# A change to a kernel

A Trainium2 kernel in raw Bass. Each change is traced through the code before it is run; then its result is given, and at the end why.

## The inputs

The reference program's inputs, by name, type and shape:

~~~text
L0_attn_a_x: float32 [4, 1024, 128]
L0_attn_a_Wq: float32 [128, 128]
L0_attn_a_Wk: float32 [128, 128]
L0_attn_a_Wv: float32 [128, 128]
L0_attn_a_Wo: float32 [128, 128]
L0_attn_b_Wq: float32 [128, 128]
L0_attn_b_bq: float32 [128]
L0_attn_b_Wk: float32 [128, 128]
L0_attn_b_bk: float32 [128]
L0_attn_b_Wv: float32 [128, 128]
L0_attn_b_bv: float32 [128]
L0_attn_b_Wa: float32 [16, 128]
L0_attn_b_ba: float32 [16]
L0_attn_b_Wb: float32 [16, 128]
L0_attn_b_bb: float32 [16]
L0_attn_b_conv_q: float32 [128, 1, 4]
L0_attn_b_conv_k: float32 [128, 1, 4]
L0_attn_b_conv_v: float32 [128, 1, 4]
L0_attn_b_Wo: float32 [128, 128]
L0_attn_b_bo: float32 [128]
L0_ffn_gate_w: float32 [128, 8]
L0_ffn_w1: float32 [8, 128, 256]
L0_ffn_w2: float32 [8, 256, 128]
L0_ffn_w3: float32 [8, 128, 256]
~~~

## The kernel

This version passes the check below. Parts that the changes do not touch are left out, as marked.

~~~python
from contextlib import ExitStack
import concourse.bass as bass
from concourse import mybir
F32 = mybir.dt.float32
BF16 = mybir.dt.bfloat16
ALU = mybir.AluOpType
ACT = mybir.ActivationFunctionType
AX = mybir.AxisListType
P = 128
H = 16
D = P // H
B = 4
S = 1024
N = B * S
NT = N // P
TB = S // P
CH = 512
NC_ = N // CH
CT = CH // P
LN_EPS = 1e-5
L2_EPS = 1e-6
NPART = 3
K1 = D + 1
R_ALL = NPART * NPART * K1
R_MAX = 96
R_END = R_MAX + NPART
GH = 4
NQ = H // GH
E, F = 8, 256
VW = D + 1
# ... lines 31 to 44 left out
class Mem:
    def __init__(self, nc, ctx, phase):
        self.nc, self.ctx, self.phase, self.used = nc, ctx, phase, []
    def sb(self, name, shape, dt=F32):
        return self.ctx.enter_context(self.nc.sbuf_tensor(f"{self.phase}_{name}", shape, dt))
# ... lines 50 to 60 left out
    def clear(self):
        numbers = sorted(s.num for s in self.used)
        with self.nc.Block() as block:
            @block.sync
            def _(sp):
                first = last = numbers[0]
                for n in numbers[1:] + [-1]:
                    if n == last + 1:
                        last = n
                        continue
                    sp.sem_clear(range(first, last + 1))
                    first = last = n
def load_and_turn_weights(nc, g, ins):
    with ExitStack() as ctx:
# ... lines 75 to 83 left out
        s_x = m.sems("x_loaded", B)
# ... lines 85 to 93 left out
        def _(sp):
# ... lines 95 to 97 left out
            for i in range(B):
                sp.dma_start(g.x[:, i * TB:(i + 1) * TB, :], xd[:, i * TB:(i + 1) * TB, :]).then_inc(s_x[i], 16)
# ... lines 100 to 128 left out
        def _(pe):
            pe.wait_ge(s_id, 1)
            pe.wait_ge(s_w, 16 * 10)
            for i in range(8):
                mm = pe.transpose(turned_ps[i // 4][:, (i % 4) * P:(i % 4 + 1) * P], raw[:, i, :], g.ident[:, :])
            mm.then_inc(s_turned, 1)
            pe.transpose(gates_ps[:, 0:48], gates[:, :], g.ident[0:48, 0:48]).then_inc(s_turned, 1)
        @block.vector
        def _(dve):
# ... lines 138 to 143 left out
            chain.done(dve.tensor_reduce(headsum[:, :, :], qk, AX.X, ALU.add))
            chain.done(dve.tensor_scalar(headmean[:, :, :], headsum[:, :, :], 1.0 / D, None, ALU.mult))
            chain.done(dve.tensor_tensor(g.wT[:, 0:2, :].rearrange("p w (d h) -> p w h d", h=H), qk,
                                         headmean[:, :, :].unsqueeze(3).to_broadcast([P, 2, H, D]), ALU.subtract))
            for b in range(B):
                dve.wait_ge(s_x[b], 16)
                for t in range(TB):
                    bn_stats_of(nc, g, b * TB + t)
            dve.tensor_scalar(g.wT[:, 0, :], g.wT[:, 0, :], 1.0 / D, None, ALU.mult)
def bn_stats_of(nc, g, tile):
    if isinstance(tile, int):
        return nc.vector.bn_stats(g.stats[:, tile, :], g.x[:, tile, :])
    one = bass.ds(tile, 1)
    return nc.vector.bn_stats(g.stats[:, one, :].rearrange("p o s -> p (o s)"),
                              g.x[:, one, :].rearrange("p o c -> p (o c)"))
def layer_norm_scales(nc, g, phase):
    with ExitStack() as ctx:
# ... lines 161 to 174 left out
        def _(dve):
# ... lines 176 to 178 left out
            dve.tensor_tensor(msum[:, :], stats[:, :, 1], stats[:, :, 4], ALU.add)
            chain.done(dve.tensor_tensor(mdiff[:, :], stats[:, :, 1], stats[:, :, 4], ALU.subtract))
            dve.tensor_tensor(m2[:, :], stats[:, :, 2], stats[:, :, 5], ALU.add)
            chain.done(dve.scalar_tensor_tensor(out=var[:, :], in0=mdiff[:, :], scalar=0.25 * P,
                                                in1=mdiff[:, :], op0=ALU.mult, op1=ALU.mult))
            dve.tensor_tensor(var[:, :], var[:, :], m2[:, :], ALU.add).then_inc(s_var, 1)
# ... lines 185 to 187 left out
            dve.scalar_tensor_tensor(out=g.nmr[:, :], in0=msum[:, :], scalar=-0.5, in1=g.rstd[:, :],
                                     op0=ALU.mult, op1=ALU.mult)
# ... lines 190 to 194 left out
def project_qkv(nc, g, scr):
    with ExitStack() as ctx:
        m = Mem(nc, ctx, "qkv")
        xn = m.sb("xn", [P, 2, CT, P])
# ... lines 199 to 229 left out
        def _(pool):
            pool.memset(g.v1[:, :, :, D:VW], 1.0).then_inc(s_ones, 1)
            n = 1
            for op in (*g.q_op, *g.k_op):
# ... lines 234 to 236 left out
            for op in g.k_op:
# ... lines 238 to 241 left out
        def _(act):
            def body(i):
                for p in range(2):
                    wait_used(act, s_turn[p], i)
                    for t in range(CT):
                        tile = (2 * i + p) * CT + t
                        ins = act.activation(xn[:, p, t, :], g.x[:, bass.ds(tile, 1), :], ACT.Identity,
                                             bias=g.nmr[:, bass.ds(tile, 1)], scale=g.rstd[:, bass.ds(tile, 1)])
                    ins.then_inc(s_xn[p], 1)
                    wait_used(act, s_out[p], 16 * NDMA * i)
                    for w in range(2):
# ... lines 253 to 255 left out
                        act.activation(parts[w][:, p, 0, :], ps_qk[w][p][:, :], ACT.Copy).then_inc(s_p1[w][p], 1)
                    for w in range(2):
                        act.wait_ge(s_r[w][p], i + 1)
                        act.activation(parts[w][:, p, 1, :], rest[w][:, p, :], ACT.Copy).then_inc(s_p2[w][p], 1)
                    act.wait_ge(s_var[p], i + 1)
                    act.activation(vparts[:, p, 0, :], ps_var[0:48, :], ACT.Copy).then_inc(s_v1[p], 1)
                    act.wait_ge(s_vr[p], i + 1)
                    act.activation(vparts[:, p, 1, :], vrest[:, p, :], ACT.Copy).then_inc(s_v2[p], 1)
            repeat(act, NC_ // 2, body)
        @block.tensor
        def _(pe):
            def body(i):
                for p in range(2):
                    pe.wait_ge(s_xn[p], i + 1)
                    wait_used(pe, s_xnT[1 - p], i + p)
                    for t in range(CT):
                        mm = pe.transpose(ps_x[:, t * P:(t + 1) * P], xn[:, p, t, :], g.ident[:, :])
                    mm.then_inc(s_turn[p], 1)
# ... lines 274 to 279 left out
                    for t in range(CT):
                        mm = pe.matmul(ps_v[:, t * P:(t + 1) * P], xnT[:, p, t * P:(t + 1) * P], g.wT[:, 2, :],
                                       start=True, stop=True)
                    mm.then_inc(s_v[p], 1)
                    wait_used(pe, s_vr[1 - p], i + p)
                    for w in range(2):
                        pe.wait_ge(s_sq[w][p], i + 1)
                        mm = pe.matmul(ps_var[0:48, :], g.varsel[:, w, :], square[w][:, p, :],
                                       start=(w == 0), stop=(w == 1))
                    mm.then_inc(s_var[p], 1)
            repeat(pe, NC_ // 2, body)
        @block.vector
        def _(dve):
            dve.wait_ge(s_ones, 1)
            def body(i):
                for p in range(2):
# ... lines 296 to 303 left out
                    for t in range(CT):
                        ins = dve.tensor_copy(g.v1[:, bass.ds((2 * i + p) * CT + t, 1), :, 0:D],
# ... lines 306 to 317 left out
            repeat(dve, NC_ // 2, body)
        @block.sync
        def _(sp):
            def body(i):
                for p in range(2):
                    at = (2 * i + p) * CH
                    for w in range(2):
                        sp.wait_ge(s_p3[w][p], i + 1)
                        sp.dma_start(scr.terms[w][:, 0:D, :, bass.ds(at, CH)].rearrange("i d h t -> (d h) i t"),
                                     parts[w][:, p, :, :]).then_inc(s_out[p], 16)
                    sp.wait_ge(s_v3[p], i + 1)
                    for w in range(2):
                        sp.dma_start(scr.terms[w][:, D, :, bass.ds(at, CH)].rearrange("i h t -> h i t"),
                                     vparts[32 * w:32 * w + H, p, :, :]).then_inc(s_out[p], 16)
            repeat(sp, NC_ // 2, body)
# ... lines 333 to 344 stand in the diff
        nm_rest = m.sb("nm_rest", [STEPS, P])
        nm_parts = m.sb("nm_parts", [STEPS, 2, NPART, P], BF16)
        acc_sb = m.sb("acc_sb", [P, 2, CH])
        rsum = m.sb("rsum", [P, 2, CT, GH])
        ps_max = m.ps("ps_max", [P, 2, S])
        ps_prob = m.ps("ps_prob", [P, 2, CH])
        ps_acc = m.ps("ps_acc", [P, CH])
        ps_misc = m.ps("ps_misc", [P, CH])
        comb = ps_misc[:, P:P + CT * GH * VW].rearrange("p (t g r) -> p t g r", t=CT, g=GH)
        s_clear = m.sem("cleared")
        s_load = m.sems("loaded", NQ)
        s_scored = m.sem("scored")
        s_maxed = m.sem("maxed")
        s_nmT = m.sem("negmax_turned")
        s_nmch = m.sem("negmax_chain")
# ... lines 360 to 362 left out
        s_exp = m.sem("exped")
        s_vq = m.sem("v_staged")
        s_pv = m.sem("pv")
        s_acc = m.sem("acc_copied")
        s_comb = m.sem("combined")
        s_rsum = m.sem("rsum")
        s_misc = m.sem("misc_read")
        last_b = B - 1
        def batches(eng, body):
            body(0, True, False)
            with eng.Fori(1, last_b) as b:
                body(b, False, False)
            body(last_b, False, True)
        def prev(b, s):
            return (b, s - 1) if s else (b - 1, NQ - 1)
        def nxt(b, s, k):
            return (b, s + k) if s + k < NQ else (b + 1, s + k - NQ)
        block = m.block()
        @block.gpsimd
        def _(pool):
            pool.memset(vq[:, :, :, :], 0.0).then_inc(s_clear, 1)
            pool.wait_ge(s_clear, 1)
            def body(b, first, last):
                for s in range(NQ):
# ... lines 387 to 393 stand in the diff
            batches(pool, body)
        @block.sync
        def _(sp):
            def load(b, s):
                heads = slice(s * GH, (s + 1) * GH)
                tok = bass.ds(b * S, S)
                for i in range(NPART):
                    row = i * NPART * K1
                    sp.dma_start(k_op[s][row:row + NPART * K1, :, :],
                                 scr.terms[1][:, :, heads, tok].rearrange("j d h t -> (j d) h t")
                                 ).then_inc(s_load[s], 16)
                    for j in range(NPART):
                        sp.dma_start(q_op[s][row + j * K1:row + (j + 1) * K1, :, :],
                                     scr.terms[0][i, :, heads, tok]).then_inc(s_load[s], 16)
            def max_rows(u, s):
                sp.wait_ge(s_nmp, u + 1)
                for i in range(NPART):
                    sp.dma_start(q_op[s][R_MAX + i:R_MAX + i + 1, :, :].rearrange("o g t -> o (g t)"),
                                 nm_parts[:, s % 2, i, :]).then_inc(s_nmrow, 16)
            for s in range(NQ):
                load(0, s)
            max_rows(0, 0)
            def body(b, first, last):
                for s in range(NQ):
                    if not (last and s == NQ - 1):
                        max_rows(NQ * b + s + 1, (s + 1) % NQ)
                    if not last:
                        sp.wait_ge(s_prob, 2 * STEPS * (NQ * b + s + 1))
                        load(b + 1, s)
            batches(sp, body)
# ... lines 424 to 441 stand in the diff
                if j == 0:
                    pe.wait_ge(s_nmrow, 16 * NPART * (u + 1))
                if not (isinstance(b, int) and b == 0 and s == 0 and j < 2):
                    pe.wait_ge(s_exp, 2 * STEPS * u + j - 1)
# ... lines 446 to 466 stand in the diff
                                   g.ident[:, :].rearrange("p (g r) -> p g r", g=GH)[:, :, 0:VW],
                                   start=True, stop=True)
                mm.then_inc(s_comb, 1)
            def turn_max(b, s):
                u = NQ * b + s
                pe.wait_ge(s_maxed, STEPS * (u + 1))
                if not (isinstance(b, int) and b == 0 and s == 0):
# ... lines 474 to 505 stand in the diff
            def body(b, first, last):
                for s in range(NQ):
# ... lines 508 to 522 stand in the diff
                u = NQ * b + s
                dve.wait_ge(s_nmT, u + 1)
                if not (isinstance(b, int) and b == 0 and s < 2):
                    dve.wait_ge(s_nmrow, 16 * NPART * (u - 1))
                chain = Count(dve, s_nmch, 4 * u)
                rows, rest, parts = nm_rows[:, :], nm_rest[:, :], nm_parts[:, s % 2]
                ins = dve.tensor_copy(rows, ps_misc[0:STEPS, 0:P])
                ins.then_inc(s_misc, 1)
                dve.wait_ge(s_misc, 1 if isinstance(u, int) and u == 0 else 3 * u)
                chain.done(dve.tensor_copy(parts[:, 0, :], rows))
                chain.done(dve.tensor_tensor(rest, rows, parts[:, 0, :], ALU.subtract))
# ... lines 534 to 545 stand in the diff
                dve.reciprocal(rsum[:, half, :, :], comb[:, :, :, D]).then_inc(s_rsum, 1)
                dve.wait_ge(s_rsum, 2 * u + half + 1)
                for t in range(CT):
                    tile = b * TB + half * CT + t
                    out = g.o[:, bass.ds(tile, 1), s * GH * D:(s + 1) * GH * D].rearrange(
                        "p o (g d) -> p (o g) d", g=GH)
                    ins = dve.tensor_tensor(out, comb[:, t, :, 0:D],
                                            rsum[:, half, t, :].unsqueeze(2).to_broadcast([P, GH, D]), ALU.mult)
                ins.then_inc(s_misc, 1)
            for a in range(STEPS):
                reduce_max(0, 0, a)
            split_max(0, 0)
            for a in range(LEAD):
                reduce_max(0, 1, a)
            def body(b, first, last):
                for s in range(NQ):
                    for i in range(STEPS):
                        a = i + LEAD
# ... lines 564 to 581 stand in the diff
        m = Mem(nc, ctx, "oproj")
        stage = m.sb("stage", [P, 2, CT, P])
        oT = m.sb("oT", [P, 2, CH])
        ps_t = [m.ps(f"ps_t{p}", [P, CH]) for p in range(2)]
        ps_y = [m.ps(f"ps_y{p}", [P, CH]) for p in range(2)]
        s_st = m.sems("staged", 2)
        s_turn = m.sems("turned", 2)
        s_oT = m.sems("oT", 2)
        s_y = m.sems("y", 2)
        s_add = m.sems("added", 2)
        block = m.block()
        @block.scalar
        def _(act):
            def body(i):
                for p in range(2):
                    wait_used(act, s_turn[p], i)
                    act.activation(stage[:, p, :, :], g.o[:, bass.ds((2 * i + p) * CT, CT), :],
                                   ACT.Copy).then_inc(s_st[p], 1)
            repeat(act, NC_ // 2, body)
        @block.tensor
        def _(pe):
            def body(i):
                for p in range(2):
                    pe.wait_ge(s_st[p], i + 1)
                    wait_used(pe, s_oT[p], i)
                    for t in range(CT):
                        mm = pe.transpose(ps_t[p][:, t * P:(t + 1) * P], stage[:, p, t, :], g.ident[:, :])
                    mm.then_inc(s_turn[p], 1)
                    pe.wait_ge(s_oT[p], i + 1)
                    wait_used(pe, s_add[p], i)
                    for t in range(CT):
                        mm = pe.matmul(ps_y[p][:, t * P:(t + 1) * P], oT[:, p, t * P:(t + 1) * P],
                                       g.wT[:, 3, :], start=True, stop=True)
                    mm.then_inc(s_y[p], 1)
            repeat(pe, NC_ // 2, body)
        @block.vector
        def _(dve):
            def body(i):
                for p in range(2):
                    dve.wait_ge(s_turn[p], i + 1)
                    wait_used(dve, s_y[p], i)
                    dve.tensor_copy(oT[:, p, :], ps_t[p][:, :]).then_inc(s_oT[p], 1)
                for p in range(2):
                    dve.wait_ge(s_y[p], i + 1)
                    xc = g.x[:, bass.ds((2 * i + p) * CT, CT), :]
                    dve.tensor_tensor(xc, xc, ps_y[p][:, :].rearrange("p (t c) -> p t c", t=CT),
                                      ALU.add).then_inc(s_add[p], 1)
                    dve.wait_ge(s_add[p], i + 1)
                    for t in range(CT):
                        bn_stats_of(nc, g, (2 * i + p) * CT + t)
            repeat(dve, NC_ // 2, body)
def normalise_and_turn(nc, g, phase, xnT, logits=None):
    with ExitStack() as ctx:
        m = Mem(nc, ctx, phase)
        xn = m.sb("xn", [P, 2, CT, P])
        xnc = m.sb("xnc", [P, 2, CH])
        ps_t = [m.ps(f"ps_t{p}", [P, CH]) for p in range(2)]
        ps_l = [m.ps(f"ps_l{p}", [P, CT, E]) for p in range(2)]
# ... lines 640 to 647 left out
        def _(act):
            def body(i):
                for p in range(2):
                    wait_used(act, s_turn[p], i)
                    for t in range(CT):
                        tile = (2 * i + p) * CT + t
                        ins = act.activation(xn[:, p, t, :], g.x[:, bass.ds(tile, 1), :], ACT.Identity,
                                             bias=g.nmr[:, bass.ds(tile, 1)], scale=g.rstd[:, bass.ds(tile, 1)])
                    ins.then_inc(s_xn[p], 1)
                for p in range(2):
                    act.wait_ge(s_xnc[p], i + 1)
                    act.activation(xnT[:, bass.ds((2 * i + p) * CH, CH)], xnc[:, p, :],
                                   ACT.Copy).then_inc(s_copy[p], 1)
            repeat(act, NC_ // 2, body)
        @block.tensor
        def _(pe):
            def body(i):
                for p in range(2):
                    pe.wait_ge(s_xn[p], i + 1)
                    wait_used(pe, s_xnc[p], i)
                    for t in range(CT):
                        mm = pe.transpose(ps_t[p][:, t * P:(t + 1) * P], xn[:, p, t, :], g.ident[:, :])
                    mm.then_inc(s_turn[p], 1)
                if logits is None:
                    return
                for p in range(2):
                    pe.wait_ge(s_xnc[p], i + 1)
                    wait_used(pe, s_lout[p], i)
                    for t in range(CT):
                        mm = pe.matmul(ps_l[p][:, t, :], xnc[:, p, t * P:(t + 1) * P], g.gate_w[:, :],
                                       start=True, stop=True)
                    mm.then_inc(s_log[p], 1)
            repeat(pe, NC_ // 2, body)
        @block.vector
        def _(dve):
            def body(i):
# ... lines 684 to 691 left out
                for p in range(2):
                    dve.wait_ge(s_log[p], i + 1)
                    dve.tensor_copy(logits[:, bass.ds((2 * i + p) * CT, CT), :], ps_l[p][:, :, :]
                                    ).then_inc(s_lout[p], 1)
            repeat(dve, NC_ // 2, body)
def route_top2(nc, g, phase, logits, route):
    with ExitStack() as ctx:
# ... lines 699 to 718 left out
        def _(dve):
# ... lines 720 to 722 left out
            for i, src in enumerate((logits, left)):
                chain.done(dve.tensor_reduce(best[:, i, :], src[:, :, :], AX.X, ALU.max))
                chain.done(dve.tensor_tensor(at[:, :, :], src[:, :, :], wide(best[:, i, :]), ALU.is_equal))
                chain.done(dve.tensor_tensor(at[:, :, :], at[:, :, :], ranks, ALU.mult))
                chain.done(dve.tensor_reduce(index[:, i, :], at[:, :, :], AX.X, ALU.max))
                chain.done(dve.tensor_tensor(hot[i][:, :, :], wide(index[:, i, :]), ranks, ALU.is_equal))
                if i == 0:
                    chain.done(dve.scalar_tensor_tensor(out=left[:, :, :], in0=hot[0][:, :, :], scalar=-3e38,
                                                        in1=logits[:, :, :], op0=ALU.mult, op1=ALU.add))
# ... lines 732 to 734 left out
            chain.done(dve.tensor_tensor(hot[0][:, :, :], hot[0][:, :, :], wide(weight[:, 0, :]), ALU.mult))
            chain.done(dve.tensor_tensor(hot[1][:, :, :], hot[1][:, :, :], wide(weight[:, 1, :]), ALU.mult))
            dve.tensor_tensor(route[:, :, :], hot[0][:, :, :], hot[1][:, :, :], ALU.add)
# ... lines 738 to 741 left out
def moe(nc, g, ins, phase, xnT, route, norm_next):
    with ExitStack() as ctx:
# ... lines 744 to 752 left out
        ps_y = [m.ps(f"ps_y{i}", [P, CT, P]) for i in range(2)]
# ... lines 754 to 759 left out
        s_y = m.sem("y")
        s_add = m.sem("added")
# ... lines 762 to 769 left out
        def _(pe):
            def hidden(c, e):
                k = c * E + e
                for i in range(MF):
                    for w, ps, s, read in ((w1, ps_1, s_1, s_silu), (w3, ps_3, s_3, s_h)):
                        wait_used(pe, read, MF * (k - 1) + i + 1)
                        pe.matmul(ps[i][:, :], w[:, e, i * P:(i + 1) * P], xnT[:, bass.ds(c * CH, CH)],
                                  start=True, stop=True).then_inc(s, 1)
            def down(c, e):
                k = c * E + e
                wait_used(pe, s_add, k - 1)
                pe.wait_ge(s_h, MF * (k + 1))
                for t in range(CT):
                    for i in range(MF):
                        mm = pe.matmul(ps_y[e % 2][:, t, :], hT[:, e % 2, i, t * P:(t + 1) * P],
                                       w2[:, e, i, :], start=(i == 0), stop=(i == MF - 1))
                mm.then_inc(s_y, 1)
            pe.wait_ge(s_w13, 16 * 2 * E)
            pe.wait_ge(s_w2, 16 * E)
            def body(c):
                for e in range(E):
# ... lines 791 to 793 left out
                    elif not (isinstance(c, int) and c == 0):
# ... lines 795 to 808 left out
        def _(dve):
            def product(c, e):
                k = c * E + e
                wait_used(dve, s_y, k - 1)
                for i in range(MF):
# ... lines 814 to 816 left out
                    dve.tensor_tensor(hT[:, e % 2, i, :], gate[:, i, :], ps_3[i][:, :], ALU.mult).then_inc(s_h, 1)
            def add(c, e):
                k = c * E + e
                dve.wait_ge(s_y, k + 1)
                wait_used(dve, s_add, k)
                for t in range(CT):
                    xt = g.x[:, bass.ds(c * CT + t, 1), :].rearrange("p o c -> p (o c)")
                    ins = dve.scalar_tensor_tensor(
                        out=xt, in0=ps_y[e % 2][:, t, :],
                        scalar=route[:, bass.ds(c * CT + t, 1), e:e + 1].rearrange("p o c -> p (o c)"),
                        in1=xt, op0=ALU.mult, op1=ALU.add)
                ins.then_inc(s_add, 1)
            def stats_of_chunk(c):
                dve.wait_ge(s_add, E * (c + 1))
                for t in range(CT):
                    bn_stats_of(nc, g, c * CT + t)
            def body(c):
                for e in range(E):
                    product(c, e)
                    if e:
                        add(c, e - 1)
                    elif not (isinstance(c, int) and c == 0):
                        add(c - 1, E - 1)
# ... lines 840 to 842 left out
            add(NC_ - 1, E - 1)
# ... lines 844 to 889 left out
def project_conv(nc, g, scr, xnT, sumsq):
    with ExitStack() as ctx:
# ... lines 892 to 903 left out
        s_y = m.sems("y", 3)
# ... lines 905 to 911 left out
        def _(pool):
            pool.memset(u[:, :, 0:LEFT], 0.0).then_inc(s_pad, 1)
            pool.wait_ge(s_pad, 1)
            pool.memset(u[:, :, LEFT + S:], 0.0).then_inc(s_pad, 1)
        @block.tensor
        def _(pe):
            def body(b):
                for w in range(3):
                    wait_used(pe, s_u[w], b)
                    for i in range(HB):
                        mm = pe.matmul(ps[w][i][:, :], g.wT[:, 4 + w, :],
                                       xnT[:, bass.ds(b * S + i * CH, CH)], start=True, stop=True)
                    mm.then_inc(s_mm[w], 1)
                wait_used(pe, s_ss, b)
                for w in range(2):
                    pe.wait_ge(s_sq[w], b + 1)
                    for t in range(TB):
                        mm = pe.matmul(ps_s[:, w, t:t + 1], sq[:, w, t * P:(t + 1) * P], g.ones[:, 0:1],
                                       start=True, stop=True)
                mm.then_inc(s_sum, 1)
            repeat(pe, B, body)
        @block.scalar
        def _(act):
            act.wait_ge(s_pad, 2)
            def body(b):
                for w in range(3):
                    act.wait_ge(s_mm[w], b + 1)
                    wait_used(act, s_y[w], b)
# ... lines 940 to 943 left out
                for w in range(3):
                    act.wait_ge(s_y[w], b + 1)
# ... lines 946 to 953 left out
        def _(dve):
            def body(b):
                for w in range(3):
# ... lines 957 to 960 left out
                    for j in range(1, K):
                        ins = dve.scalar_tensor_tensor(out=y[:, w, :], in0=u[:, w, j:j + S],
                                                       scalar=g.conv[:, w, j:j + 1], in1=y[:, w, :],
                                                       op0=ALU.mult, op1=ALU.add)
                        if j < K - 1:
                            taps.done(ins)
                    ins.then_inc(s_y[w], 1)
                dve.wait_ge(s_sum, b + 1)
                dve.tensor_copy(sumsq[:, :, bass.ds(b * TB, TB)], ps_s[:, :, :]).then_inc(s_ss, 1)
            repeat(dve, B, body)
        @block.sync
        def _(sp):
            def body(b):
                for w in range(3):
                    sp.wait_ge(s_z[w], b + 1)
                    sp.dma_start(scr.qkv[w][:, bass.ds(b * S, S)], z[:, w, :]).then_inc(s_out[w], 16)
            repeat(sp, B, body)
            for w in range(3):
                sp.wait_ge(s_out[w], 16 * B)
def l2_norms(nc, g, scr, sumsq, q_scale):
    with ExitStack() as ctx:
# ... lines 982 to 996 left out
        def _(dve):
            chain = Count(dve, s_chain)
            dve.wait_ge(s_norm, 1)
            chain.done(dve.tensor_scalar(norm[:, :, :], norm[:, :, :], L2_EPS, None, ALU.add))
            chain.done(dve.reciprocal(inv[:, :, :], norm[:, :, :]))
            dve.tensor_copy(q_scale[:, :], inv[:, 0, :])
# ... lines 1003 to 1013 left out
L = 8
TH = S // 2
LB = TH // L
# ... lines 1017 to 1019 left out
NW = S // W
def solve_and_scan(nc, g, scr, q, k_chan, a_chan):
    with ExitStack() as ctx:
# ... lines 1023 to 1029 left out
        part = m.sb("part", [P, D * LB * (L - 1)])
# ... lines 1031 to 1054 left out
        LOADS = 2 * 4
        block = m.block()
        @block.sync
        def _(sp):
            lanes = [(th, b, slice(HALF * th + H * b, HALF * th + H * (b + 1)),
                      slice(b * S + th * TH, b * S + (th + 1) * TH)) for th in range(2) for b in range(B)]
# ... lines 1061 to 1075 left out
            sp.wait_ge(s_kout, 16 * 2 * B)
            sp.dma_start(k_chan[:, :], scr.k).then_inc(s_kchan, 16)
            def store_u(w):
                p = w % 2
                sp.wait_ge(s_step, 6 * WB * (w + 1))
                for dh in range(2):
                    for b in range(B):
                        lane = slice(HALF * dh + H * b, HALF * dh + H * (b + 1))
                        tok = slice(b * S + w * W, b * S + (w + 1) * W)
# ... lines 1085 to 1087 left out
            for w in range(NW):
                p, n = w % 2, w // 2
                if n:
                    sp.wait_ge(s_uout[p], 16 * 2 * B * n)
                src = slice(HALF * (w * W // TH), HALF * (w * W // TH + 1))
                t0 = w * W % TH
                tok, blocks = slice(t0, t0 + W), slice(t0 // L, t0 // L + WB)
                for dh in range(2):
                    dst = slice(HALF * dh, HALF * (dh + 1))
# ... lines 1097 to 1103 left out
            for p in range(2):
                sp.wait_ge(s_uout[p], 16 * 2 * B * (NW // 2))
# ... lines 1106 to 1113 left out
        def _(dve):
# ... lines 1115 to 1121 left out
            dve.wait_ge(s_in, 16 * 8 * B)
            dve.tensor_tensor(k[:, :, :], k[:, :, :], lanes(k_scale[:, :], D), ALU.mult).then_inc(s_scaled, 1)
            dve.tensor_tensor(X[:, 0:D, :], X[:, 0:D, :], lanes(ab[:, 1, :], D), ALU.mult)
            for t in range(1, L):
                chain.done(dve.tensor_tensor(dec[:, t, :, 0:t], dec[:, t - 1, :, 0:t],
                                             a3[:, :, t:t + 1].to_broadcast([P, LB, t]), ALU.mult))
            chain.done(dve.tensor_tensor(w3, dec[:, :, :, 0].rearrange("p t c -> p c t"),
                                         a3[:, :, 0:1].to_broadcast([P, LB, L]), ALU.mult))
            dve.tensor_copy(end[:, :], w3[:, :, L - 1])
            dve.wait_ge(s_scaled, 1)
            chain.done(dve.scalar_tensor_tensor(out=k_scale[:, :], in0=whole[:, :], scalar=-1.0,
                                                in1=ab[:, 1, :], op0=ALU.mult, op1=ALU.mult))
            chain.done(dve.tensor_tensor(X[:, D:2 * D, :], k[:, :, :], lanes(k_scale[:, :], D), ALU.mult))
            for t in range(1, L):
                prod = part[:, 0:LB * t * D].rearrange("p (c i e) -> p c i e", c=LB, e=D)
                at_t = k4[:, :, :, t].rearrange("p e c -> p c e").unsqueeze(2).to_broadcast([P, LB, t, D])
                chain.done(dve.tensor_tensor(prod, k4[:, :, :, 0:t].rearrange("p e c i -> p c i e"), at_t,
                                             ALU.mult))
                Mt = M[:, t, :, 0:t]
                chain.done(dve.tensor_reduce(Mt, prod, AX.X, ALU.add))
                chain.done(dve.tensor_tensor(Mt, Mt, dec[:, t, :, 0:t], ALU.mult))
                chain.done(dve.tensor_tensor(Mt, Mt, b3[:, :, t:t + 1].to_broadcast([P, LB, t]), ALU.mult))
            for t in range(1, L):
                prod = part[:, 0:D * LB * t].rearrange("p (r c i) -> p r c i", r=D, c=LB)
                for rows in (slice(0, D), slice(D, 2 * D)):
                    chain.done(dve.tensor_tensor(prod, X4[:, rows, :, 0:t],
                                                 M[:, t, :, 0:t].unsqueeze(1).to_broadcast([P, D, LB, t]),
                                                 ALU.mult))
                    chain.done(dve.tensor_reduce(red[:, :, :], prod, AX.X, ALU.add))
                    chain.done(dve.tensor_tensor(X4[:, rows, :, t], X4[:, rows, :, t], red[:, :, :],
                                                 ALU.subtract))
            dve.wait_ge(s_kout, 16 * 2 * B)
            dve.tensor_tensor(k4, k4, dec[:, L - 1, :, :].unsqueeze(1).to_broadcast([P, D, LB, L]),
                              ALU.mult).then_inc(s_ready, 1)
            def body(i):
                for p in range(2):
                    dve.wait_ge(s_win[p], 16 * LOADS * (i + 1))
                    step = Count(dve, s_step, 6 * WB * (2 * i + p))
                    for c in range(WB):
                        tok = slice(c * L, (c + 1) * L)
                        xw_t = xw[:, p, :, tok].rearrange("p e i -> p i e").unsqueeze(1).to_broadcast([P, R, L, D])
                        u_t = xv[:, p, :, tok]
                        step.done(dve.tensor_tensor(
                            p1[:, :, :, :], St[:, :, :].unsqueeze(2).to_broadcast([P, R, L, D]), xw_t, ALU.mult))
                        step.done(dve.tensor_reduce(r1[:, :, :], p1[:, :, :, :], AX.X, ALU.add))
                        step.done(dve.tensor_tensor(u_t, u_t, r1[:, :, :], ALU.add))
                        step.done(dve.tensor_tensor(
                            p2[:, :, :, :], u_t.unsqueeze(2).to_broadcast([P, R, D, L]),
                            kd[:, p, :, tok].unsqueeze(1).to_broadcast([P, R, D, L]), ALU.mult))
                        step.done(dve.tensor_reduce(r2[:, :, :], p2[:, :, :, :], AX.X, ALU.add))
                        step.done(dve.scalar_tensor_tensor(
                            out=St[:, :, :], in0=St[:, :, :], scalar=decay[:, p, c:c + 1], in1=r2[:, :, :],
                            op0=ALU.mult, op1=ALU.add))
            repeat(dve, NW // 2, body)
def delta_out(nc, g, scr, q_scale, q, k, a):
    with ExitStack() as ctx:
# ... lines 1178 to 1184 left out
        kd = m.sb("kd", [P, 2, S])
        St = m.sb("St", [P, 2, S])
        qS = m.sb("qS", [P, 2, S])
        oT = m.sb("oT", [P, S])
        ps_k = [m.ps(f"ps_k{p}", [P, S]) for p in range(2)]
        ps_o = m.ps("ps_o", [P, S])
        ps_y = [m.ps(f"ps_y{i}", [P, CT, P]) for i in range(2)]
# ... lines 1192 to 1198 left out
        s_S = m.sem("S")
# ... lines 1200 to 1202 left out
        s_y = m.sem("y")
        s_add = m.sem("added")
        block = m.block()
        @block.sync
        def _(sp):
            for b in range(B):
                tok = slice(b * S, (b + 1) * S)
# ... lines 1210 to 1222 left out
        def _(pe):
            pe.matmul(ps_y[0][:, 0, :], g.ones[0:1, :], g.bo_row[:, :], start=True, stop=True).then_inc(s_bo, 1)
            pe.wait_ge(s_sel, 2 * D + 1)
            pe.wait_ge(s_bias, 1)
            def spread_k(b, e):
                n = D * b + e
                wait_used(pe, s_kd, n - 1)
                for i in range(2):
                    mm = pe.matmul(ps_k[e % 2][:, i * CH:(i + 1) * CH], spread[:, e, :],
                                   k[:, bass.ds(b * S + i * CH, CH)], start=True, stop=True)
                mm.then_inc(s_k, 1)
            def sum_o(b, e):
                n = D * b + e
                pe.wait_ge(s_qS, n + 1)
                if e == 0:
                    wait_used(pe, s_oT, b)
                for i in range(2):
                    mm = pe.matmul(ps_o[:, i * CH:(i + 1) * CH], gather[:, e, :, :].rearrange("p h d -> p (h d)"),
                                   qS[:, e % 2, i * CH:(i + 1) * CH], start=(e == 0), stop=(e == D - 1))
                mm.then_inc(s_o, 1)
            def project(b):
                pe.wait_ge(s_oT, b + 1)
                wait_used(pe, s_add, b)
                for t in range(TB):
                    mm = pe.matmul(ps_y[t // CT][:, t % CT, :], oT[:, t * P:(t + 1) * P], g.wT[:, 7, :],
# ... lines 1248 to 1260 stand in the diff
            dve.tensor_copy(bo[:, :], ps_y[0][:, 0, :]).then_inc(s_bias, 1)
            dve.wait_ge(s_bias, 1)
            dve.tensor_tensor(g.x[:, :, :], g.x[:, :, :], bo[:, :].unsqueeze(1).to_broadcast([P, NT, P]), ALU.add)
            dve.wait_ge(s_same, 4)
            dve.tensor_reduce(rowsel[:, :], g.ident[:, :].rearrange("p (h e) -> p e h", h=H), AX.X,
                              ALU.add).then_inc(s_sel, 1)
            dve.wait_ge(s_sel, 1)
            for e in range(D):
                dve.tensor_scalar(spread[:, e, :], same[:, :, :].rearrange("p h d -> p (h d)"),
                                  rowsel[:, e:e + 1], None, ALU.mult).then_inc(s_sel, 1)
                dve.tensor_copy(gather[:, e, :, e], same[:, :, e]).then_inc(s_sel, 1)
            for b in range(B):
                dve.wait_ge(s_in[b], 16)
            def spread_u(b, e):
                n = D * b + e
# ... lines 1276 to 1281 stand in the diff
                for e in range(D):
                    n = D * b + e
                    dve.wait_ge(s_kd, n + 1)
                    dve.tensor_tensor_scan(St[:, e % 2, :], a[:, tok], kd[:, e % 2, :], 0.0, ALU.mult,
                                           ALU.add).then_inc(s_S, 1)
                    if e < D - 1:
                        spread_u(b, e + 1)
# ... lines 1289 to 1305 stand in the diff
                act.wait_ge(s_o, D * (b + 1))
                wait_used(act, s_y, b)
                for i in range(2):
                    ins = act.activation(oT[:, i * CH:(i + 1) * CH], ps_o[:, i * CH:(i + 1) * CH], ACT.Copy)
                ins.then_inc(s_oT, 1)
            repeat(act, B, body)
class Shared:
    pass
def store(nc, out, x, name):
    with nc.semaphore(name) as s_out, nc.Block() as block:
        @block.sync
        def _(sp):
            sp.dma_start(out.rearrange("b (t p) c -> p (b t) c", p=P), x[:, :, :]).then_inc(s_out, 16)
            sp.wait_ge(s_out, 16)
def build(nc, ins, out, stop=None):
# ... lines 1321 to 1327 left out
    with ExitStack() as ctx:
# ... lines 1329 to 1345 left out
        with ExitStack() as actx:
            ma = Mem(nc, actx, "a")
            g.o = ma.sb("o", [P, NT, P])
            with ExitStack() as vctx:
                mv = Mem(nc, vctx, "av")
                g.v1 = mv.sb("v1", [P, NT, H, VW])
                g.q_op = [mv.sb(f"q_op{s}", [P, GH, S], BF16) for s in range(NQ)]
                g.k_op = [mv.sb(f"k_op{s}", [P, GH, S], BF16) for s in range(NQ)]
# ... lines 1354 to 1363 left out
        with ExitStack() as bctx:
            mb = Mem(nc, bctx, "b")
            q_scale = mb.sb("q_scale", [P, NT])
# ... lines 1367 to 1373 left out
            l2_norms(nc, g, scr, sumsq, q_scale)
# ... lines 1375 to 1378 left out
            delta_out(nc, g, scr, q_scale, q, k, a)
# ... lines 1380 to 1386 left out
def kernel(**inputs):
# ... lines 1388 to 1391 left out
    arrays, ins = {}, {}
# ... lines 1393 to 1395 left out
        ins[name] = nc.dram_tensor(f"in_{name}", a.shape, mybir.dt.from_np(a.dtype), kind="ExternalInput").ap()
    out = nc.dram_tensor("out_x", (B, S, P), F32, kind="ExternalOutput").ap()
# ... lines 1398 to 1400 left out
~~~

## The check

Each version is built for the chip and then run in the instruction-level simulator with its race detector on. The run must end, and the outputs must be finite and agree with the reference within bounds. A version can fail by a data race, a semaphore race, a deadlock, NaN or inf, wrong values, a read of memory that it has not written, or a refusal by the build. The simulator fills memory that was never written with NaN and refuses most reads of bytes that still belong to an earlier tile.

## Change 1, to the kernel above

~~~diff
--- before.py
+++ after.py
@@ -333,12 +333,14 @@
             for p in range(2):
                 sp.wait_ge(s_out[p], 16 * NDMA * (NC_ // 2))
 LEAD = 6
+PV_LAG = 3
+PROBS = 16
 STEPS = GH * TB
 def attend(nc, g, scr):
     with ExitStack() as ctx:
         m = Mem(nc, ctx, "att")
         q_op, k_op = g.q_op, g.k_op
-        probs = m.sb("probs", [P, 8, CH])
+        probs = m.sb("probs", [P, PROBS, CH])
         vq = m.sb("vq", [P, 2, TB, 64])
         negmax = m.sb("negmax", [P, 2, STEPS])
         nm_rows = m.sb("nm_rows", [STEPS, P])
@@ -387,7 +389,7 @@
                     if not (first and s == 0):
                         pool.wait_ge(s_vq, NQ * b + s)
                     if not (first and s < 2):
-                        pool.wait_ge(s_pv, 2 * TB * (NQ * b + s - 1))
+                        pool.wait_ge(s_pv, 4 * TB * (NQ * b + s - 1))
                     pool.tensor_copy(vq[:, s % 2, :, 0:GH * VW],
                                      g.v1[:, bass.ds(b * TB, TB), s * GH:(s + 1) * GH, :].rearrange(
                                          "p t g r -> p t (g r)")).then_inc(s_vq, 1)
@@ -424,18 +426,18 @@
         LOADS = 16 * (NPART + NPART * NPART)
         @block.tensor
         def _(pe):
-            def scores_for_max(b, s, a):
+            def scores_for_max(b, s, a, k):
                 u = NQ * b + s
-                if a == 0:
-                    pe.wait_ge(s_load[s], LOADS * (b + 1))
-                if not (isinstance(b, int) and b == 0 and s == 0 and a < 2):
-                    pe.wait_ge(s_maxed, STEPS * u + a - 1)
+                if k == 0:
+                    if a == 0:
+                        pe.wait_ge(s_load[s], LOADS * (b + 1))
+                    if not (isinstance(b, int) and b == 0 and s == 0 and a < 2):
+                        pe.wait_ge(s_maxed, STEPS * u + a - 1)
                 h, qt = a // TB, a % TB
-                for k in range(S // CH):
-                    mm = pe.matmul(ps_max[:, a % 2, k * CH:(k + 1) * CH],
-                                   q_op[s][0:R_ALL, h, qt * P:(qt + 1) * P],
-                                   k_op[s][0:R_ALL, h, k * CH:(k + 1) * CH], start=True, stop=True)
-                mm.then_inc(s_scored, 1)
+                mm = pe.matmul(ps_max[:, a % 2, k * CH:(k + 1) * CH], q_op[s][0:R_ALL, h, qt * P:(qt + 1) * P],
+                               k_op[s][0:R_ALL, h, k * CH:(k + 1) * CH], start=True, stop=True)
+                if k == 1:
+                    mm.then_inc(s_scored, 1)
             def scores_for_prob(b, s, j):
                 u = NQ * b + s
                 half, kt, h = j // STEPS, j % STEPS // GH, j % GH
@@ -446,21 +448,24 @@
                 pe.matmul(ps_prob[:, j % 2, :], k_op[s][0:R_END, h, kt * P:(kt + 1) * P],
                           q_op[s][0:R_END, h, half * CH:(half + 1) * CH], start=True,
                           stop=True).then_inc(s_prob, 1)
-            def pv(b, s, v):
+            def pv(b, s, v, part):
                 u = NQ * b + s
                 half, kt = v // TB, v % TB
-                pe.wait_ge(s_exp, 2 * STEPS * u + GH * (v + 1))
-                if v == 0:
-                    pe.wait_ge(s_vq, u + 1)
+                cols = slice(part * CH // 2, (part + 1) * CH // 2)
+                if part == 0:
+                    pe.wait_ge(s_exp, 2 * STEPS * u + GH * (v + 1))
+                    if v == 0:
+                        pe.wait_ge(s_vq, u + 1)
                 if kt == 0 and not (isinstance(b, int) and b == 0 and s == 0 and half == 0):
-                    pe.wait_ge(s_acc, 2 * u + half)
+                    pe.wait_ge(s_acc, 2 * (2 * u + half) + part - 1)
                 for h in range(GH):
-                    mm = pe.matmul(ps_acc[32 * h:32 * h + 32, :], vq[:, s % 2, kt, VW * h:VW * h + 32],
-                                   probs[:, (GH * v + h) % 8, :], start=(kt == 0), stop=(kt == TB - 1))
+                    mm = pe.matmul(ps_acc[32 * h:32 * h + 32, cols], vq[:, s % 2, kt, VW * h:VW * h + 32],
+                                   probs[:, (GH * v + h) % PROBS, cols], start=(kt == 0 and part == 0),
+                                   stop=(kt == TB - 1))
                 mm.then_inc(s_pv, 1)
             def combine(b, s, half, last=False):
                 u = NQ * b + s
-                pe.wait_ge(s_acc, 2 * u + half + 1)
+                pe.wait_ge(s_acc, 2 * (2 * u + half + 1))
                 pe.wait_ge(s_misc, 3 * u + 1 + 2 * half - last)
                 for t in range(CT):
                     mm = pe.matmul(comb[:, t], acc_sb[:, half, t * P:(t + 1) * P],
@@ -474,32 +479,35 @@
                     pe.wait_ge(s_misc, 3 * u - 1)
                 pe.transpose(ps_misc[0:STEPS, 0:P], negmax[:, s % 2, :], g.ident[:, :]).then_inc(s_nmT, 1)
             for a in range(STEPS):
-                scores_for_max(0, 0, a)
+                for k in range(2):
+                    scores_for_max(0, 0, a, k)
             turn_max(0, 0)
             for a in range(LEAD):
-                scores_for_max(0, 1, a)
+                for k in range(2):
+                    scores_for_max(0, 1, a, k)
             def body(b, first, last):
                 for s in range(NQ):
                     for i in range(STEPS):
                         a = i + LEAD
                         k, a = (1, a) if a < STEPS else (2, a - STEPS)
-                        if not (last and s + k >= NQ):
-                            scores_for_max(*nxt(b, s, k), a)
-                        scores_for_prob(b, s, 2 * i)
-                        scores_for_prob(b, s, 2 * i + 1)
-                        if i % 2 == 1:
-                            if i > 1:
-                                pv(b, s, i // 2 - 1)
-                            elif not (first and s == 0):
-                                pv(*prev(b, s), 2 * TB - 1)
-                        if i == 4 and not (first and s == 0):
+                        for half in range(2):
+                            if not (last and s + k >= NQ):
+                                scores_for_max(*nxt(b, s, k), a, half)
+                            scores_for_prob(b, s, 2 * i + half)
+                        w = i - PV_LAG
+                        if w >= 0:
+                            pv(b, s, w // 2, w % 2)
+                        elif not (first and s == 0):
+                            pv(*prev(b, s), (w + STEPS) // 2, w % 2)
+                        if i == PV_LAG + 2 and not (first and s == 0):
                             combine(*prev(b, s), 1)
-                        if i == 20:
+                        if i == STEPS // 2 + PV_LAG + 2:
                             combine(b, s, 0)
                         if i == STEPS - LEAD + 1 and not (last and s == NQ - 1):
                             turn_max(*nxt(b, s, 1))
             batches(pe, body)
-            pv(last_b, NQ - 1, 2 * TB - 1)
+            for w in range(STEPS - PV_LAG, STEPS):
+                pv(last_b, NQ - 1, w // 2, w % 2)
             combine(last_b, NQ - 1, 1, last=True)
         @block.scalar
         def _(act):
@@ -508,15 +516,17 @@
                     u = NQ * b + s
                     for j in range(2 * STEPS):
                         act.wait_ge(s_prob, 2 * STEPS * u + j + 1)
-                        if not (first and s == 0 and j < 8):
-                            if j % GH == 0:
-                                act.wait_ge(s_pv, 2 * TB * u + j // GH - 1)
-                        act.activation(probs[:, j % 8, :], ps_prob[:, j % 2, :], ACT.Exp).then_inc(s_exp, 1)
+                        if j % GH == 0 and not (first and s == 0 and j < PROBS):
+                            act.wait_ge(s_pv, 4 * TB * u + 2 * ((j - PROBS) // GH + 1))
+                        act.activation(probs[:, j % PROBS, :], ps_prob[:, j % 2, :], ACT.Exp).then_inc(s_exp, 1)
             batches(act, body)
         @block.vector
         def _(dve):
             def reduce_max(b, s, a):
-                dve.wait_ge(s_scored, STEPS * (NQ * b + s) + a + 1)
+                u = NQ * b + s
+                dve.wait_ge(s_scored, STEPS * u + a + 1)
+                if a == 0 and not (isinstance(b, int) and b == 0 and s < 2):
+                    dve.wait_ge(s_nmT, u - 1)
                 dve.tensor_reduce(negmax[:, s % 2, a:a + 1], ps_max[:, a % 2, :], AX.X, ALU.max,
                                   negate=True).then_inc(s_maxed, 1)
             def split_max(b, s):
@@ -534,12 +544,13 @@
                 chain.done(dve.tensor_copy(parts[:, 1, :], rest))
                 chain.done(dve.tensor_tensor(rows, rest, parts[:, 1, :], ALU.subtract))
                 dve.tensor_copy(parts[:, 2, :], rows).then_inc(s_nmp, 1)
-            def copy_acc(b, s, half):
+            def copy_acc(b, s, half, part):
                 u = NQ * b + s
-                dve.wait_ge(s_pv, 2 * TB * u + TB * (half + 1))
-                if not (isinstance(b, int) and b == 0 and s == 0):
+                dve.wait_ge(s_pv, 4 * TB * u + 2 * TB * (half + 1) + part - 1)
+                if part == 0 and not (isinstance(b, int) and b == 0 and s == 0):
                     dve.wait_ge(s_comb, 2 * u + half - 1)
-                dve.tensor_copy(acc_sb[:, half, :], ps_acc[:, :]).then_inc(s_acc, 1)
+                cols = slice(part * CH // 2, (part + 1) * CH // 2)
+                dve.tensor_copy(acc_sb[:, half, cols], ps_acc[:, cols]).then_inc(s_acc, 1)
             def normalise(b, s, half):
                 u = NQ * b + s
                 dve.wait_ge(s_comb, 2 * u + half + 1)
@@ -564,18 +575,19 @@
                         k, a = (1, a) if a < STEPS else (2, a - STEPS)
                         if not (last and s + k >= NQ):
                             reduce_max(*nxt(b, s, k), a)
-                        if i == 2 and not (first and s == 0):
-                            copy_acc(*prev(b, s), 1)
-                        if i == 5 and not (first and s == 0):
+                        if PV_LAG - 2 <= i < PV_LAG and not (first and s == 0):
+                            copy_acc(*prev(b, s), 1, i - PV_LAG + 2)
+                        if i == PV_LAG + 3 and not (first and s == 0):
                             normalise(*prev(b, s), 1)
-                        if i == 18:
-                            copy_acc(b, s, 0)
-                        if i == 21:
+                        if STEPS // 2 + PV_LAG - 2 <= i < STEPS // 2 + PV_LAG:
+                            copy_acc(b, s, 0, i - STEPS // 2 - PV_LAG + 2)
+                        if i == STEPS // 2 + PV_LAG + 3:
                             normalise(b, s, 0)
                         if i == STEPS - LEAD + 2 and not (last and s == NQ - 1):
                             split_max(*nxt(b, s, 1))
             batches(dve, body)
-            copy_acc(last_b, NQ - 1, 1)
+            for part in range(2):
+                copy_acc(last_b, NQ - 1, 1, part)
             normalise(last_b, NQ - 1, 1)
 def project_out_a(nc, g):
     with ExitStack() as ctx:
@@ -1248,13 +1260,19 @@
                                    start=True, stop=True)
                 mm.then_inc(s_y, 1)
             def body(b):
+                before = not (isinstance(b, int) and b == 0)
                 for e in range(D):
                     spread_k(b, e)
-                    if e:
-                        sum_o(b, e - 1)
-                sum_o(b, D - 1)
-                project(b)
+                    if e >= 2:
+                        sum_o(b, e - 2)
+                    elif before:
+                        sum_o(b - 1, D - 2 + e)
+                    if e == 2 and before:
+                        project(b - 1)
             repeat(pe, B, body)
+            sum_o(B - 1, D - 2)
+            sum_o(B - 1, D - 1)
+            project(B - 1)
         @block.vector
         def _(dve):
             dve.wait_ge(s_bo, 1)
@@ -1276,6 +1294,17 @@
                 dve.wait_ge(s_k, n + 1)
                 dve.tensor_tensor(kd[:, e % 2, :], u[:, bass.ds(b * S, S)], ps_k[e % 2][:, :],
                                   ALU.mult).then_inc(s_kd, 1)
+            def add(b):
+                dve.wait_ge(s_y, b + 1)
+                for t in range(TB):
+                    xt = g.x[:, bass.ds(b * TB + t, 1), :].rearrange("p o c -> p (o c)")
+                    ins = dve.scalar_tensor_tensor(out=xt, in0=ps_y[t // CT][:, t % CT, :],
+                                                   scalar=q_scale[:, bass.ds(b * TB + t, 1)], in1=xt,
+                                                   op0=ALU.mult, op1=ALU.add)
+                ins.then_inc(s_add, 1)
+                dve.wait_ge(s_add, b + 1)
+                for t in range(TB):
+                    bn_stats_of(nc, g, b * TB + t)
             def body(b):
                 tok = bass.ds(b * S, S)
                 spread_u(b, 0)
@@ -1289,17 +1318,10 @@
                     dve.wait_ge(s_S, n + 1)
                     wait_used(dve, s_o, n - 1)
                     dve.tensor_tensor(qS[:, e % 2, :], q[:, tok], St[:, e % 2, :], ALU.mult).then_inc(s_qS, 1)
-                dve.wait_ge(s_y, b + 1)
-                for t in range(TB):
-                    xt = g.x[:, bass.ds(b * TB + t, 1), :].rearrange("p o c -> p (o c)")
-                    ins = dve.scalar_tensor_tensor(out=xt, in0=ps_y[t // CT][:, t % CT, :],
-                                                   scalar=q_scale[:, bass.ds(b * TB + t, 1)], in1=xt,
-                                                   op0=ALU.mult, op1=ALU.add)
-                ins.then_inc(s_add, 1)
-                dve.wait_ge(s_add, b + 1)
-                for t in range(TB):
-                    bn_stats_of(nc, g, b * TB + t)
+                    if e == 3 and not (isinstance(b, int) and b == 0):
+                        add(b - 1)
             repeat(dve, B, body)
+            add(B - 1)
         @block.scalar
         def _(act):
             def body(b):
~~~

### Trace

1. Hunks in order.
 - `probs` grows from 8 to `PROBS` = 16 slots of [P, CH] fp32; `PV_LAG = 3` is new.
 - gpsimd: the `s_pv` wait becomes `4 * TB * (NQ * b + s - 1)`.
 - tensor: `scores_for_max` is split by k, writing `ps_max`.
 - tensor: `pv` is split by `part` into column halves of `ps_acc`, with the `s_exp` and `s_vq` waits now under `if part == 0` and a new `s_acc` count; `combine` has a new `s_acc` count.
 - tensor: the loop schedule of pv, combine and the tail changes.
 - scalar: probs slot and `s_pv` wait.
 - vector: `reduce_max` gains an `s_nmT` wait; `copy_acc` is split by part; the schedule moves.
 - delta_out tensor: `sum_o` trails by two, `project` by a batch.
 - delta_out vector: `add(b)` is split out and runs at e == 3 of the next batch.

2. Space. `probs` grows by 8*512*4 = 16384 bytes per partition. Printed tensors alive here: q_op and k_op 8*8192 = 65536, v1 18432, o 16384, x 16384 if fp32 [P, NT, P], probs 32768, vq 4096, acc_sb 4096, and a few KiB of small ones, about 160 KiB. The Trainium skill's SBUF page gives about 208 KiB usable. The remaining globals are left out, but the gap is wide.

3. Is a probs slot overwritten before both parts read it? Act waits at j = 16, u = 0: `4*TB*u + 2*((j-16)//4 + 1)` = 2, both parts of v = 0, whose slots are 0..3. At j = 60: 2*12 = 24, v = 11, slots (44..47)%16 = 12..15, the slots of j = 60..63. At u = 1, j = 0: 32 - 6 = 26, v = 12, slots 0..3. Correct. The PE issues that part at i = 2v-4 for the group v scored at i = 2v, so no cycle arises.

4. pv numbering across units. At i = 0, 1, 2: w = -3, -2, -1, hence (14,1), (15,0), (15,1) of the previous unit. At i = 3: (0,0). At i = 31: w = 28, (14,0). The tail covers w = 29..31. So 32 increments per unit, matching `4 * TB`. The pool wait 32*(u-1) covers all of unit u-2, which held the same vq slot. `s_exp` for v is needed at i = 2v+3, while scores j = 4v+3 go out at i = 2v+1. Closed.

5. Accumulation bits. `start=(kt == 0 and part == 0)`: the first matmul of part 0 clears bits over the whole bank for its quadrant 32h, as the PSUM page of the Trainium skill says. Part 1 with kt = 0 has no start, finds its columns' bits clear and overwrites. Part 0's columns were set and add at kt = 1. At the next half, the clear leaves part 1's old data in place. Values are right.

6. Who touches bank `ps_acc` together? `ps_acc` is [P, CH] fp32, 2048 bytes, exactly one bank. Take u = 0, half = 0. DVE at i = 17 calls `copy_acc(b, s, 0, 0)`, waiting `s_pv >= 4*TB*u + 2*TB*(half+1) + part - 1` = 16 - 1 = 15. Increment 15 is pv w = 14, that is v = 7, part 0. The copy then reads columns 0:256 on all 128 partitions.
 The PE at i = 18 issues pv w = 15: v = 7, part 1, writing columns 256:512 in all four quadrants. Its waits: the `s_exp` wait sits under `if part == 0`; `kt == 0` is false, so no `s_acc` wait. Could another wait between order it? At i = 18 `scores_for_max` waits `s_maxed` for the score two back, reduced by DVE at i = 16, before the copy; `scores_for_prob` waits on `s_exp`, from Act, whose waits are `s_prob` and `s_pv`, neither from DVE. Nothing makes w = 15 follow the copy, and the copy asks only for count 15, so nothing makes the copy follow w = 15.

7. The other half of the handover. At i = 18 DVE copies part 1 after `s_pv >= 16`, reading columns 256:512. The PE at i = 19 issues pv w = 16: v = 8, kt = 0, part 0, waiting `s_acc >= 2*(2u + half) + part - 1` = 2*1 - 1 = 1. Increment 1 is the copy of part 0 alone. So the write to columns 0:256 may overlap the read of columns 256:512: same bank, same quadrants. Here `s_maxed` reaches the reduce of DVE i = 17, which precedes both copies, and does not help. The part 1 write itself waits for 2, so addresses never overlap; the bank does. Per the PSUM page, disjoint columns of one bank and quadrant still collide, reads against TensorE writes included. The old code waited for all pv before one copy, and for that copy before the next start; those full-bank waits are gone. The same pair recurs at each unit's i = 1 and 2 for half 1.

8. Does the handover hang? pv w = 0 of u = 1 needs `s_acc >= 3`, copied at DVE i = 1 with `s_pv >= 31`, PE's w = -2 at i = 1. PE i = 3 needs the reduce of i = 1, preceding that copy. `combine(prev, 1)` at i = 5 needs 4, copied at i = 2. No cycle. `s_comb >= 2u+half-1` guards acc_sb; only DVE raises `s_acc`, only PE `s_pv`.

9. `reduce_max` waits `s_nmT >= u-1`, the transpose of u-2 from the same negmax slot. The `s_misc` order stays normalise 1, normalise 0, split (i = 6, 22, 28), so ps_misc counts stand.

10. delta_out. For b >= 1, PE e = 0, 1 finish sums 6, 7 of b-1; e = 2 runs sum_o(b, 0) after `s_oT >= b`, then project(b-1). DVE add(b-1) after e = 3 waits `s_y >= b`, produced at PE e = 2, which needs nothing of DVE's batch b later than qS of e = 0. qS at n needs sum n-2, issued at PE step n. DVE's kd(e+1) needs spread_k(e+1), issued at PE e+1, after sum_o(e-1), whose qS is earlier. No cycle, and ps_y is guarded by `s_add`.

11. Forecast: values, counts and space appear sound, but steps 6 and 7 leave PE writes and DVE reads of the single `ps_acc` bank unordered in every half handover. That is a PSUM bank conflict, expected in the attention phase, before delta_out. Some doubt remains if the overlap were judged by timing alone.

Verdict before the run: it fails with a data race (chance of passing: 12 in 100).

### Result

The version failed with a data race.

~~~text
PsumBankConflict: PSUM bank conflict (core 0): PE WRITE(att_ps_acc) and the earlier DVE READ(att_ps_acc) both use PSUM bank 6, partitions 0-31, and nothing orders them: the earlier instruction is DVE instruction #198 and engine PE is only synchronized with DVE instructions through #196.
Prior Instruction I-9357 : DVE TensorCopy wait:S[att_pv]>=15 out=[dt.float32@att_acc_sb_set:[[1024, 128], [1, 256]]] in=[dt.float32@att_ps_acc_set:[[512, 128], [1, 256]]]  update:S[att_acc_copied]++1
Current Instruction I-1558 :  PE Matmult out=[dt.float32@att_ps_acc_set+256:[[512, 32], [1, 256]]] in=[dt.float32@att_probs_set+6400:[[8192, 128], [1, 256]], dt.float32@att_vq_set+448:[[1024, 128], [1, 32]]] start_tensor_calc=False stop_tensor_calc=True tile_size=(128, 32) tile_position=(0, 0) 
~~~

## Trying a fix

Step 6 found it: the message's DVE read is the part 0 copy after `att_pv` >= 15; its PE write is v = 7, part 1, h = 0, at column 256 of bank 6. Step 7's early `s_acc` count is the same slip. Both waits need whole-bank counts.

~~~diff
--- before.py
+++ after.py
@@ -458,5 +458,5 @@
                         pe.wait_ge(s_vq, u + 1)
                 if kt == 0 and not (isinstance(b, int) and b == 0 and s == 0 and half == 0):
-                    pe.wait_ge(s_acc, 2 * (2 * u + half) + part - 1)
+                    pe.wait_ge(s_acc, 2 * (2 * u + half))
                 for h in range(GH):
                     mm = pe.matmul(ps_acc[32 * h:32 * h + 32, cols], vq[:, s % 2, kt, VW * h:VW * h + 32],
@@ -547,5 +547,5 @@
             def copy_acc(b, s, half, part):
                 u = NQ * b + s
-                dve.wait_ge(s_pv, 4 * TB * u + 2 * TB * (half + 1) + part - 1)
+                dve.wait_ge(s_pv, 4 * TB * u + 2 * TB * (half + 1))
                 if part == 0 and not (isinstance(b, int) and b == 0 and s == 0):
                     dve.wait_ge(s_comb, 2 * u + half - 1)
~~~

Each copy now follows all 16 increments of its half, and the next start follows both copies. No cycle appears: the copy at DVE i = 17 needs PE i = 18, whose score needs only the reduction of i = 16; w = 16 at PE i = 19 needs the DVE copy of i = 18. Space is unchanged. The remaining risk is a fault hidden behind this one, in the unstarted part 1 accumulation or in `delta_out`; it seems small. Chance of passing: 86 in 100.

The patched version stopped with an error in the simulator.

~~~text
RuntimeError: I-1558: start=False matmul into att_ps_acc outside an open accumulation group in that PSUM bank (none started, already stopped, or the data belongs to another group): missing start=True?
~~~

### A second try, on top of the first

The first fault is gone and one that it hid shows: I-1558, the same matmul that the conflict named, now gets past that point. It is v = 7, part 1, h = 0, with kt = TB - 1 = 7. In `pv`, change 1 starts the bank once, by `kt == 0 and part == 0`, but leaves `stop=(kt == TB - 1)` true for both parts. At w = 14 part 0 stops the group in quadrant h = 0; at w = 15 part 1 arrives with start=False, outside any open group. The message's alternative "already stopped" fits. A second start in part 1 would be wrong: it would open a new group and lose part 1's sum over kt = 0 to 6. The one group needs its one stop on its last matmul, part 1 of kt = 7, in each quadrant. The other printed groups pair start and stop.

~~~diff
--- before.py
+++ after.py
@@ -462,5 +462,5 @@
                     mm = pe.matmul(ps_acc[32 * h:32 * h + 32, cols], vq[:, s % 2, kt, VW * h:VW * h + 32],
                                    probs[:, (GH * v + h) % PROBS, cols], start=(kt == 0 and part == 0),
-                                   stop=(kt == TB - 1))
+                                   stop=(kt == TB - 1 and part == 1))
                 mm.then_inc(s_pv, 1)
             def combine(b, s, half, last=False):
~~~

Each quadrant of `ps_acc` now has one group per half: started at w = 0 or 16, stopped at w = 15 or 31, and part 1's seven earlier steps were already accepted without a start. Both copies wait for 16 or 32 increments, so they read after the stop. No count or space total changes. What is left is a check that ties a stop to its own columns, or a hidden fault in `delta_out`; both seem unlikely. Chance of passing: 87 in 100.

The patched version passed the check.

The pass agrees with both rules: whole-bank counts in both directions, and one stop on the last matmul of the shared group. The wait edits cure the bank conflict; the stop edit meets the simulator's rule on groups. The version was not run on a chip. The overlap of each half copy with the other half's matmuls is given up, though the split stays. The two wait edits were not tested singly. The first forecast called the hidden risk small, yet the stop fault in `pv` was there.

## Why change 1 failed

The deciding rule comes from the first message and the Trainium skill's PSUM page: TensorE and VectorE must not use one bank and 32-partition quadrant together, even at disjoint columns. The original kernel was protected by one full copy after `2 * TB * u + TB * (half + 1)`, with the next start behind it.

The second run adds the simulator's rule that a start=False matmul, issued as in this kernel, needs an open group in its bank and quadrant. The original kernel had one matmul per quadrant and kt, so start and stop paired.

A chip would be harmed by the first fault whenever the accesses overlap: the page reports PSUM_COLLISION, status 1004 and wrong reads. That timing was not run. For the second, the page measures no effect of the last-matmul flag on trn2, so the stop edit only quiets the check.

The trace in hindsight. The forecast was right, and by the real cause; step 6 decided it. The result settles step 11's doubt: the checker judges by ordering, not by timing.

Step 5's account of the bits holds, but it looked at start alone. The stop that part 0 makes at kt = TB - 1 went unexamined, so a second fault stood behind the first and showed only once the waits were mended.

Step 10 is false in "spread_k(e+1), issued at PE e+1, after sum_o(e-1)": the loop calls `spread_k(b, e)` first, so it follows sum_o(e-2), and sum_o(e-1) comes after it. The absence of a cycle still holds. The step leans on `wait_used`, whose body is left out.

Step 7's second pair, `s_acc` 1 against the copy of columns 256:512, was never reported by a run; its arithmetic holds, and the patched version removes it by waiting for `2 * (2 * u + half)`.

To carry over. When a PSUM accumulation and its copy-out are split into column halves of one bank, check that each copy is ordered, one way or the other, against every matmul that writes the same bank and quadrant, those of the other half and of the next group included, because the conflict unit is bank and quadrant, not columns. Where the halves share one start, the simulator also needs the group, for matmuls issued as in this kernel, to stay open until its last matmul in that bank and quadrant.
